# A change to a kernel

A Trainium2 kernel in raw Bass for eight cores. Each change is traced through the code before it is run; then its result is given, and at the end why.

## The inputs

The reference program's inputs, by name, type and shape, before any split over the cores:

~~~text
x: float32 [8, 128, 256]
ctx_2048: float32 [8, 128, 256]
mask_BxS2_bk0: bool [8, 128]
L0_xattn_W_qkv: float32 [768, 256]
L0_xattn_W_o: float32 [256, 256]
L0_xattn_beta_q: float32 []
L0_xattn_beta_k: float32 []
L0_xattn_gate: float32 []
L0_xattn_log_tau: float32 []
L0_ffn_gate_w: float32 [256, 8]
L0_ffn_w1: float32 [8, 256, 128]
L0_ffn_b1: float32 [8, 128]
L0_ffn_w2: float32 [8, 128, 256]
L0_ffn_b2: float32 [8, 256]
L0_ffn_shared_w1: float32 [256, 256]
L0_ffn_shared_b1: float32 [256]
L0_ffn_shared_w2: float32 [256, 256]
L0_ffn_shared_b2: float32 [256]
L1_xattn_Wq: float32 [256, 256]
L1_xattn_Wk: float32 [256, 256]
L1_xattn_Wv: float32 [256, 256]
L1_ffn_gate_w: float32 [8, 256]
L1_ffn_w1: float32 [8, 256, 176]
L1_ffn_w3: float32 [8, 256, 176]
L1_ffn_w2: float32 [8, 176, 256]
L1_ffn_sw1: float32 [256, 352]
L1_ffn_sw3: float32 [256, 352]
L1_ffn_sw2: float32 [352, 256]
L2_ffn_router_w: float32 [64, 256]
L2_ffn_gate_up_proj: float32 [64, 128, 256]
L2_ffn_down_proj: float32 [64, 256, 64]
L2_ffn_shared_gate_w: float32 [64, 256]
L2_ffn_shared_up_w: float32 [64, 256]
L2_ffn_shared_down_w: float32 [256, 64]
L2_ffn_shared_expert_gate_w: float32 [1, 256]
L3_xattn_Wh: float32 [2, 128, 128]
L3_xattn_wg_w: float32 [256, 256]
L3_xattn_wo_w: float32 [256, 256]
L3_xattn_gn_gamma: float32 [256]
L3_xattn_gn_beta: float32 [256]
L3_ffn_w_gate: float32 [256, 8]
L3_ffn_w_gate_up: float32 [8, 256, 256]
L3_ffn_w_down: float32 [8, 128, 256]
L3_ffn_w_sh_gate_up: float32 [256, 1024]
L3_ffn_w_sh_down: float32 [512, 256]
~~~

## The kernel

This version passes the check below. Parts that the changes do not touch are left out, as marked.

~~~python
from contextlib import ExitStack
import concourse.bass as bass
from concourse import mybir
F32 = mybir.dt.float32
F32R = mybir.dt.float32r
U8 = mybir.dt.uint8
ALU = mybir.AluOpType
ACT = mybir.ActivationFunctionType
AX = mybir.AxisListType
P = 128
D = 256
K = D // P
CORES = 8
B = 8
SQ = P // B
T = B * P
LN_EPS = 1e-5
RMS_EPS = 1e-6
GN_EPS = 1e-3
HEADS1 = 32
HD1 = D // HEADS1
G4 = 4 * HD1
GROUPS1 = D // G4
PAIR = 2 * SQ
STEP = 3 * SQ
HALF = HEADS1 // K
ROWS = P // 2
QUART = HALF // 2
TASKS = [(0, 1, True), (1, 1, True), (2, 1, True), (4, 1, False), (3, 1, True), (5, 1, False), (6, 2, False)]
TASK_BANKS = [0, 1, 0, 4, 1, 0, 1]
SORT_TASKS, GAP_TASK, END_TASK = [0, 1, 2], 3, 4
TASKS_AFTER = [[5], [6]]
TURNS_AFTER = [[], [0], [1], [2], [3]]
CENTRED_FIRST = 5
SUMS_AFTER = {0: (0, 3), 2: (3, 6), 3: (6, 8)}
CLIP = 54
NEG = -3.0e38
class Ffn:
    def __init__(self, experts, unit, shared, gate_rows, top, up, act, widths, shared_last=False):
        self.experts, self.gate_rows, self.top, self.up, self.act = experts, gate_rows, top, up, act
        rows = [(unit, e) for e in range(experts)]
        rows = rows + [(shared, experts)] if shared_last else [(shared, None)] + rows
        edges = [sum(u for u, _ in rows[:i]) for i in range(len(rows) + 1)]
        self.groups, at = [], 0
        for width in widths:
            cut = [(max(a, at), min(b, at + width), e) for a, b, (_, e) in zip(edges, edges[1:], rows)]
            self.groups.append(Group(up, at, width, [(a - at, b - a, e) for a, b, e in cut if b > a]))
            at += width
        assert at == edges[-1]
class Group:
    def __init__(self, up, first, width, segments):
        self.up, self.first, self.width, self.segments = up, first, width, segments
        self.chunks = [(a, min(P, width - a)) for a in range(0, width, P)]
        self.down_at = up * K * width
        self.down_cols = len(self.chunks) * D
        self.cols = self.down_at + self.down_cols
FFN = [
    Ffn(8, 128, 256, 8, 2, 1, ACT.Gelu, [256, 512, 384, 128]),
    Ffn(8, 176, 352, 8, 2, 2, ACT.Silu, [352, 512, 512, 256, 128]),
    Ffn(64, 64, 64, 65, 8, 2, ACT.Silu, [512] * 7 + [384, 192], shared_last=True),
    Ffn(8, 128, 512, 8, 2, 2, ACT.Silu, [512, 512, 384, 128]),
]
GROUPS = [g for f in FFN for g in f.groups]
BASE = [sum(len(f.groups) for f in FFN[:n]) for n in range(len(FFN) + 1)]
MAXW = 512
DOWNW = max(g.down_cols for g in GROUPS)
SPLIT0 = BASE[1]
POOL_SPLIT = [BASE[1], BASE[1] + 1, BASE[1] + 2]
UP_SEMS, DOWN_SLOTS = 8, 4
WARM_START = 6
WARM_SUM = [0, 0]
WARM_TURN = [0, 0, 5, 0, 1, 1, 3, 1]
WARM_TURNED = [1, 1, 1, 1, 1, 0, 1, 1]
WARM_QUERIES, WARM_GROUP_NORM = 1, 2
WH_AT = 3 * K * D
WHT_AT = WH_AT + K * P
GATE_AT = []
# ... lines 78 to 81 left out
REST_W = _at
F0_HIDDEN = sum(g.width for g in FFN[0].groups)
EARLY = 2 * K * D + 2 * K * D + F0_HIDDEN + 5 * B * HEADS1
RING, HIGHS = 12800, 8192
EARLY_AT = RING - EARLY
KF_AT = HIGHS - K * T - B * D
def places(sizes, room):
    spans, at = [], 0
    for n in sizes:
        at = 0 if at + n > room else at
        spans.append((at, at + n))
        at += n
    over = [max([j for j in range(i) if spans[j][0] < b and spans[j][1] > a], default=None) for i, (a, b) in enumerate(spans)]
    return spans, over
RING_SPANS, RING_OVER = places([g.down_at for g in GROUPS], RING)
HIGH_SPANS, HIGH_OVER = places([g.down_at for g in GROUPS[SPLIT0:]], HIGHS)
LATER_LOADS = sorted([(RING_OVER[g], 0, g) for g in range(11, len(GROUPS))] + [(g - DOWN_SLOTS + 2, 1, g) for g in range(8, len(GROUPS))])
SPLIT_BLOCKS = [2 * n + 1 for n in range(1, len(FFN))]
def program(nc, x_in, ident_in, coef_in, attn0_in, ctx_t, ctx_n, kv_in, rest_in, mask_in, b1_in, b2_in,
            gamma_in, beta_in, decay_in, headmask_in, w_in, out):
    with ExitStack() as ctx:
        def sb(name, shape, dt=F32):
            return ctx.enter_context(nc.sbuf_tensor(name, shape, dt))
        def sem(name):
            return ctx.enter_context(nc.semaphore(name))
# ... lines 107 to 112 left out
        ident = sb("ident", [P, P])
        spare = sb("spare", [P, P])
        early = ExitStack()
        def sb_early(name, shape):
            return early.enter_context(nc.sbuf_tensor(name, shape, F32))
# ... lines 118 to 123 left out
        with nc.sbuf_tensor("up_ring", [P, RING], F32) as up_ring:
# ... lines 125 to 127 left out
        turned_keys.enter_context(nc.sbuf_tensor("highs_only", [P, KF_AT], F32))
        kf = turned_keys.enter_context(nc.sbuf_tensor("kf", [P, B, D], F32))
        kt = turned_keys.enter_context(nc.sbuf_tensor("kt", [P, K, T], F32))
# ... lines 131 to 134 left out
        cn = sb("cn", [P, B, D + 1])
        rest_w = sb("rest_w", [P, REST_W])
        g3 = sb("g3", [P, 2, P])
        down_ring = sb("down_ring", [P, DOWN_SLOTS, DOWNW])
        b2 = sb("b2", [FFN[0].experts + 1, D])
        gb = sb("gb", [P, 2 * D])
        gam, bet = gb[:, 0:D], gb[:, D:2 * D]
        gb_row = sb("gb_row", [1, 2 * D])
        ones_r = sb("ones_r", [1, P], F32R)
        dec = sb("dec", [P, 2 * SQ])
        masku, maskf, maskb = sb("masku", [P, P], U8), sb("maskf", [P, P]), sb("maskb", [P, P])
        valid = sb("valid", [P, 1])
        rstd_s = sb("rstd_s", [P, 1])
        headmask = sb("headmask", [P, HALF + SQ])
        rowmask = sb("rowmask", [P, QUART])
        cvec, cwork = sb("cvec", [P, 4]), sb("cwork", [P, 8])
        qt = sb("qt", [P, K, P])
        qd = sb("qd", [P, K, B * STEP])
        ed = sb("ed", [P, B * STEP])
        sc, work, ex, ep = (sb(n, [P, P]) for n in ("sc", "work", "ex", "ep"))
        top, negm, esum, rsum = sb("top", [P, 56]), sb("negm", [P, 1]), sb("esum", [P, 1]), sb("rsum", [P, 1])
        avt = sb("avt", [P, K, P])
        with nc.sbuf_tensor("ksq", [P, B, D], F32) as ksq:
            pass
        v3 = sb("v3", [P, B, D])
        with nc.sbuf_tensor("wo_c", [P, K, D + 1], F32) as wo_c, nc.sbuf_tensor("shifted", [P, D + 1], F32) as shifted, \
                nc.sbuf_tensor("wbet_t", [P, K, P], F32) as wbet_t:
            pass
        vo = sb("vo", [P, B, GROUPS1, 2 * G4])
        qsq, qn = sb("qsq", [P, D]), sb("qn", [P, D])
        qss, q_y, q_a, q_b, q_h = (sb(n, [P, HEADS1]) for n in ("qss", "q_y", "q_a", "q_b", "q_h"))
        minus_means, wo_means = sb("minus_means", [P, B]), sb("wo_means", [P, K])
        rms_eps, unused = sb("rms_eps", [P, 1]), sb("unused", [P, 1])
        with nc.sbuf_tensor("b1_row", [1, F0_HIDDEN], F32) as b1_row:
            pass
        rr = sb("rr", [P, K, 2, 4, P])
        with nc.sbuf_tensor("avn", [P, D], F32) as avn:
            pass
        y1, r1 = sb("y1", [P, D]), sb("r1", [P, HEADS1])
        with nc.sbuf_tensor("b1_h", [1, F0_HIDDEN], F32R) as b1_h, nc.sbuf_tensor("b1_l", [1, F0_HIDDEN], F32R) as b1_l:
            pass
        phase1 = ExitStack()
        e1 = phase1.enter_context(nc.sbuf_tensor("e1", [P, 4, 512], F32))
        qx = phase1.enter_context(nc.sbuf_tensor("qx", [P, K, B // 2, QUART, 2 * SQ], F32))
# ... lines 179 to 182 left out
        a_own = sb("a_own", [P, 2 * P])
        a1, at = sb("a1", [P, 2 * SQ]), sb("at", [P, 2 * SQ])
        lg, le, gates, m8 = sb("lg", [P, 65]), sb("le", [P, 65]), sb("gates", [P, 65]), sb("m8", [P, 8])
        nlm, gsum, grec, gone = (sb(n, [P, 1]) for n in ("nlm", "gsum", "grec", "gone"))
        gt = sb("gt", [FFN[0].experts + 1, P])
        ps = ctx.enter_context(nc.psum_tensor("ps", [P, 8, 512], F32))
        ld_wo = sem("ld_wo")
        ld_ct, ld_kv = [sem(f"ld_ct{k}") for k in range(K)], [sem(f"ld_kv{k}") for k in range(K)]
        ld_x, ld_ident, ld_a0, ld_cn, ld_rest, ld_gates, ld_b1, ld_b2, ld_coef, ld_gb = (sem(n) for n in (
            "ld_x", "ld_ident", "ld_a0", "ld_cn", "ld_rest", "ld_gates", "ld_b1", "ld_b2", "ld_coef", "ld_gb"))
        ld_dec, ld_mask, ld_headmask = sem("ld_dec"), sem("ld_mask"), sem("ld_headmask")
        b1_hi, b1_lo, b1_ps, b1_ready, gb_ps, gb_ready = (sem(n) for n in (
            "b1_hi", "b1_lo", "b1_ps", "b1_ready", "gb_ps", "gb_ready"))
        up_loaded = [sem(f"up_loaded{s}") for s in range(UP_SEMS)]
        down_loaded = [sem(f"down_loaded{s}") for s in range(DOWN_SLOTS)]
        stored = sem("stored")
        const_ready, dve_step = sem("const_ready"), sem("dve_step")
        mv_ready, rstd_ready, xn_ready, x_added = (sem(n) for n in ("mv_ready", "rstd_ready", "xn_ready", "x_added"))
        spare_ready, ones_ready = sem("spare_ready"), sem("ones_ready")
        coef_exp, g3_ps, g3_ready = sem("coef_exp"), sem("g3_ps"), sem("g3_ready")
        xt_ps, xt_ready = [sem("xt_ps0"), sem("xt_ps1")], [sem("xt_ready0"), sem("xt_ready1")]
        qd_ready = [sem("qd_ready0"), sem("qd_ready1")]
        q_ps, z3_ps = [sem("q_ps0"), sem("q_ps1")], [sem("z3_ps0"), sem("z3_ps1")]
        sc_ps = sem("sc_ps")
        negm_ready, ex_ready, ep_ready, ept_ps, ed_ready = (sem(n) for n in (
            "negm_ready", "ex_ready", "ep_ready", "ept_ps", "ed_ready"))
        v3_ps, v3_ready, diag_zero = sem("v3_ps"), sem("v3_ready"), sem("diag_zero")
        kss_ready, key_roots, xth_ps = sem("kss_ready"), sem("key_roots"), sem("xth_ps")
        qss_ready, qrs_ready = sem("qss_ready"), sem("qrs_ready")
        avn_ready, avt_ps = sem("avn_ready"), sem("avt_ps")
        av_ps, y_ps = sem("av_ps"), sem("y_ps")
# ... lines 214 to 232 left out
        def rest(n, k):
            return rest_w[:, (n * K + k) * D:(n * K + k + 1) * D]
        w_out = rest_w[:, 2 * K * D:3 * K * D].rearrange("p (k d) -> p k d", k=K)
        def router(n, k):
            a = GATE_AT[n] + k * FFN[n].gate_rows
            return rest_w[:, a:a + FFN[n].gate_rows]
        def weights(g, a, b):
            first = RING_SPANS[g][0]
            return up_ring[:, first + a:first + b]
        def low_halves(g, a, b):
            first = RING_SPANS[g][0]
            return low_ring[:, first + a:first + b]
        def highs(g, a, b):
            first = HIGH_SPANS[g - SPLIT0][0]
            return high_ring[:, first + a:first + b]
        def halves_of(g):
            n = GROUPS[g].down_at
            return (0, n // 2), (n // 2, n)
        def loaded(g):
            return up_loaded[g % UP_SEMS], 16 * (g // UP_SEMS + 1)
        def lows(g):
            return len([i for i in range(SPLIT0, g + 1) if i not in POOL_SPLIT])
        def pool_lows(g):
            return len([i for i in range(SPLIT0, g + 1) if i in POOL_SPLIT])
        def row_spans(group):
            full = sum(P for _, size in group.chunks if size == P)
            spans = [(group.width - full, slice(full, full + P))] if full < group.width else []
            return spans + ([(P, slice(0, full))] if full else [])
        def xt_count(block):
            return block + 1 if block < 4 else block
        def keys(b):
            return slice(b * P, (b + 1) * P)
        def batches(j):
            b, n, _ = TASKS[j]
            return slice(b, b + n)
        def tasks_for(first, end):
            return max(j for j, (b, n, _) in enumerate(TASKS) if b < end and b + n > first) + 1
        def with_values(j):
            return len([t for t in TASKS[:j + 1] if t[2]])
        def own(windows):
            if len(windows.shape) == 3:
                return windows.rearrange("p k (b t) -> p k b t", t=STEP)[:, :, :, 0:SQ]
            return windows.rearrange("p (b t) -> p b t", t=STEP)[:, :, 0:SQ]
        def window(b):
            a = b * STEP - b % 2 * SQ
            return slice(a, a + PAIR)
        def pair(b):
            return slice(b // 2 * PAIR, (b // 2 + 1) * PAIR)
        UNITS = [(c, w) for c in range(K) for w in range(B // 2)]
        def mixed(c, r):
            return (rr[:, c, r, :, :].rearrange("p h (b t) -> p h b t", t=SQ),
                    ps[:, 4 + 2 * c + r, :].rearrange("p (b h t) -> p h b t", b=B, h=4))
        LAST_UNIT = len(UNITS) - 1
        def unit_heads(u):
            return [slice(0, QUART), slice(QUART, HALF)] if u == LAST_UNIT else [slice(0, HALF)]
        def score_banks(u):
            return 2 * (u % 2)
        def mixes(c, r):
            return 4 * c + 4 + (r if c == K - 1 else 0)
        B1_BANKS = [(0, slice(1024, F0_HIDDEN)), (1, slice(0, 512)), (4, slice(512, 1024))]
        GATE_BANK, UP_BANK, HT_BANK, Y_BANK, X_BANK = 0, 2, 4, 6, 7
        Q_BANKS, AV_BANKS, Z_BANKS = [2, 5], [5, 3], [0, 3]
        TOKEN_BANKS = [UP_BANK, X_BANK]
        HEAD_BANKS, TURN_BANKS, OUT_BANK = [2, 5], [5, 3], 1
# ... lines 297 to 299 left out
        def _(sp):
            sp.dma_start(x[:, :], x_in).then_inc(ld_x, 16)
            sp.dma_start(ident[:, :], ident_in).then_inc(ld_ident, 16)
            sp.dma_start(attn0_w[:, 0, :, :].rearrange("p k d -> p (k d)"), attn0_in[:, 0:K * D]).then_inc(ld_a0, 16)
            for k in range(K):
                sp.dma_start(ct[:, k, :], ctx_t[k * P:(k + 1) * P, :]).then_inc(ld_ct[k], 16)
            for k in range(K):
                sp.dma_start(kv_w[:, k, :], kv_in[:, k * 2 * D:(k + 1) * 2 * D]).then_inc(ld_kv[k], 16)
            sp.dma_start(cn[:, :, 0:D], ctx_n.rearrange("b p d -> p b d")).then_inc(ld_cn, 16)
            sp.dma_start(attn0_w[:, 1, :, :].rearrange("p k d -> p (k d)"), attn0_in[:, K * D:2 * K * D]).then_inc(ld_wo, 16)
            sp.dma_start(rest_w[:, GATE_AT[0]:], rest_in[:, GATE_AT[0]:]).then_inc(ld_gates, 16)
            KV_AT = EARLY_AT + 2 * K * D + F0_HIDDEN
            def load_up(g):
                n, (a, b) = GROUPS[g].down_at, RING_SPANS[g]
                if RING_OVER[g] is not None:
                    sp.wait_ge(up_ps, RING_OVER[g] + 1)
                if b > EARLY_AT:
                    sp.wait_ge(y_ps, 1)
                if b > EARLY_AT + 2 * K * D:
                    sp.wait_ge(z_ready, SPLIT0)
                if b > KV_AT:
                    sp.wait_ge(vals_ps, 2)
                if b > KV_AT + 2 * K * D:
                    sp.wait_ge(sk_ready, 2 * len(UNITS) if b > RING - B * HEADS1 else 1)
                sp.dma_start(weights(g, 0, n), w_in[g][:, 0:n]).then_inc(loaded(g)[0], 16)
            def load_down(g):
                a, n, last = GROUPS[g].down_at, GROUPS[g].down_cols, g - DOWN_SLOTS
                if last >= 0:
                    sp.wait_ge(dn_ps, last + 1)
                sp.dma_start(down_ring[:, g % DOWN_SLOTS, 0:n], w_in[g][:, a:a + n]).then_inc(down_loaded[g % DOWN_SLOTS], 16)
            load_up(0)
            load_up(1)
            load_down(0)
            sp.dma_start(b2[:, :], b2_in).then_inc(ld_b2, 16)
            load_up(2)
            load_down(1)
            load_up(3)
            load_down(2)
            load_up(4)
            sp.dma_start(rest_w[:, 0:GATE_AT[0]], rest_in[:, 0:GATE_AT[0]]).then_inc(ld_rest, 16)
            sp.dma_start(headmask[:, :], headmask_in).then_inc(ld_headmask, 16)
            load_down(3)
            load_up(5)
            sp.dma_start(masku[:, :], mask_in).then_inc(ld_mask, 16)
            sp.dma_start(dec[:, :], decay_in).then_inc(ld_dec, 16)
            sp.dma_start(gb_row[:, 0:D], gamma_in.rearrange("(o c) -> o c", o=1)).then_inc(ld_gb, 16)
            sp.dma_start(gb_row[:, D:2 * D], beta_in.rearrange("(o c) -> o c", o=1)).then_inc(ld_gb, 16)
            load_up(6)
            load_up(7)
            load_down(4)
            load_down(5)
            load_up(8)
            load_down(6)
            load_down(7)
            load_up(10)
            load_up(9)
            for _, second, g in LATER_LOADS:
                if second:
                    load_down(g)
                else:
                    load_up(g)
            sp.wait_ge(x_added, 4)
            sp.dma_start(out, x[:, :]).then_inc(stored, 16)
            sp.wait_ge(stored, 16)
        @block_.gpsimd
        def _(pool):
            pool.memset(mhalf[:, :], -0.5).then_inc(const_ready, 1)
            pool.memset(rms_eps[:, :], RMS_EPS).then_inc(const_ready, 1)
            pool.wait_ge(const_ready, 2)
            pool.memset(qd[:, :, :], 0.0).then_inc(diag_zero, 1)
            def power(block):
                pool.wait_ge(mv_ready, block + 1)
                pool.tensor_tensor(rstd[:, :], var_eps[:, :], mhalf[:, :], ALU.pow).then_inc(rstd_ready, 1)
            def key_squares(j):
                pool.wait_ge(kf_ready, j + 1)
                pool.tensor_tensor(ksq[:, batches(j), :], kf[:, batches(j), :], kf[:, batches(j), :], ALU.mult).then_inc(ksq_ready, 1)
            power(0)
            pool.memset(ed[:, :], 0.0).then_inc(diag_zero, 1)
            pool.memset(vo[:, :, :, G4:2 * G4], 1.0).then_inc(const_ready, 1)
            for j in SORT_TASKS:
                key_squares(j)
            power(1)
            for j in range(len(SORT_TASKS), len(TASKS)):
                key_squares(j)
            def low_up(g):
                for p, (a, b) in enumerate(halves_of(g)):
                    pool.wait_ge(wup_hi, 2 * (g - SPLIT0) + 1 + p)
                    last = pool.tensor_tensor(low_halves(g, a, b), weights(g, a, b), highs(g, a, b).bitcast(F32), ALU.subtract)
                last.then_inc(wup_rest, 1)
            power(2)
            pool.wait_ge(kt_ps, B // 2)
            pool.wait_ge(qn_ready, 1)
            for g in POOL_SPLIT:
                low_up(g)
            for block in (3, 4, 5, 6):
                power(block)
            pool.wait_ge(gn_ready, 1)
            pool.tensor_tensor(rstd[:, :], var_eps[:, :], mhalf[:, :], ALU.pow).then_inc(gnr_ready, 1)
            power(7)
        @block_.tensor
        def _(pe):
            def stay_busy(steps, bank=X_BANK):
                for _ in range(steps):
                    pe.matmul(ps[:, bank, 0:P], spare[:, :], spare[:, :], start=True, stop=True)
            def turn(block):
                stay_busy(WARM_TURN[block], bank=UP_BANK + 1 if block == 2 else X_BANK)
                for k in range(K):
                    half = xn[:, k * P:(k + 1) * P]
                    pe.wait_ge(xn_ready, 2 * block + k + 1)
                    pe.transpose(ps[:, TOKEN_BANKS[k], 0:P], half, ident[:, :]).then_inc(xt_ps[k], 1)
                    if block in SPLIT_BLOCKS:
                        last = pe.transpose(ps[:, HT_BANK, k * P:(k + 1) * P], half, ident[:, :])
                if block in SPLIT_BLOCKS:
                    last.then_inc(xth_ps, 1)
                stay_busy(WARM_TURNED[block], bank=HT_BANK + 1 if block == 3 else UP_BANK + 1)
            def tokens(block, k):
                pe.wait_ge(xt_ready[k], xt_count(block))
                return xt[:, k, :]
            def project(dst, w, source):
                for k in range(K):
                    last = pe.matmul(dst, source(k), w(k), start=k == 0, stop=k == K - 1)
                return last
            def own_products(dst, weights, moving, steps, ready=()):
                for k in range(steps):
                    if k:
                        for signal in ready:
                            pe.wait_ge(*signal)
                    for i in range(2):
                        for b in range(i, B, 2):
                            last = pe.matmul(dst(pair(b)), weights(k, window(b)), moving(k, b),
                                             start=i == 0 and k == 0, stop=i == 1 and k == steps - 1)
                return last
            def own_keys(bank, ready=()):
                return own_products(lambda rows: ps[rows, bank, 0:P], lambda k, c: qd[:, k, c],
                                    lambda k, b: ct[:, k, keys(b)], K, ready)
            def own_context(bank, width):
                return own_products(lambda rows: ps[rows, bank, 0:width], lambda _, c: ed[:, c], lambda _, b: cn[:, b, 0:width], 1)
            def residual(block):
                if block:
                    pe.wait_ge(x_added, block)
                else:
                    pe.wait_ge(ld_x, 16)
                pe.matmul(ps[:, Y_BANK, 0:D], ident[:, :], x[:, :], start=True, stop=False)
            def centred_residual(block, width):
                pe.wait_ge(xn_ready, 2 * block + 2)
                pe.matmul(ps[:, Y_BANK, 0:width], ident[:, :], xn[:, 0:width], start=True, stop=False)
            def keys_values(j, steps=range(K)):
                b, n, values = TASKS[j]
# ... lines 448 to 463 left out
            def key_turns(w):
                pe.wait_ge(kf_ready, tasks_for(2 * w, 2 * w + 2))
                if w == 0:
                    pe.wait_ge(gt_ready, 1)
                else:
                    pe.wait_ge(kt_ready, w)
                for k in range(K):
                    for t in range(2):
                        last = pe.transpose(ps[:, X_BANK, (2 * k + t) * P:(2 * k + t + 1) * P],
                                            kf[:, 2 * w + t, k * P:(k + 1) * P], ident[:, :])
                last.then_inc(kt_ps, 1)
            def bias_rows():
                pe.wait_ge(ones_ready, 1)
                for halves, row in ((b1_hi, b1_h), (b1_lo, b1_l)):
                    for i, (bank, c) in enumerate(B1_BANKS):
                        pe.wait_ge(halves, i + 1)
                        last = pe.matmul(ps[:, bank, 0:c.stop - c.start], ones_r[:, :], row[:, c], start=row is b1_h, stop=row is b1_l)
                        if row is b1_l:
                            last.then_inc(b1_ps, 1)
            def attend0():
                pe.wait_ge(spare_ready, 1)
                stay_busy(WARM_START)
                pe.wait_ge(ld_ident, 16)
                turn(0)
                bias_rows()
                pe.wait_ge(ld_a0, 16)
                for e in range(K):
                    for k in range(K):
                        last = pe.matmul(ps[:, Q_BANKS[e], 0:P], attn0_w[:, 0, k, e * P:(e + 1) * P], tokens(0, k),
                                         start=k == 0, stop=k == K - 1)
                    last.then_inc(q_ps[e], 1)
                pe.wait_ge(ld_ct[0], 16)
                pe.wait_ge(qd_ready[0], 1)
                own_keys(3, ready=[(ld_ct[1], 16), (qd_ready[1], 1)]).then_inc(sc_ps, 1)
                for j in SORT_TASKS:
                    keys_values(j)
                pe.wait_ge(ep_ready, 1)
                pe.transpose(ps[:, 5, 0:P], ep[:, :], ident[:, :]).then_inc(ept_ps, 1)
                keys_values(GAP_TASK, steps=[0])
                pe.wait_ge(ld_cn, 16)
                pe.wait_ge(ed_ready, 1)
# ... lines 505 to 511 left out
                for k in range(K):
                    pe.wait_ge(av_ready[k], 1)
                    last = pe.matmul(ps[:, Y_BANK, 0:D], avt[:, k, :], attn0_w[:, 1, k, :], start=False, stop=k == K - 1)
                last.then_inc(y_ps, 1)
                keys_values(END_TASK)
# ... lines 517 to 540 left out
            def hidden_turn(g):
                pe.wait_ge(h_ready, g + 1)
                if g >= 2:
                    pe.wait_ge(ht_ready, g - 1)
                for a, size in GROUPS[g].chunks:
                    last = pe.transpose(ps[0:size, HT_BANK + g % 2, a:a + P], hid[:, g % 2, a:a + size], ident[:, :])
                last.then_inc(ht_ps, 1)
            def down(g, first, last_group):
                group, slot = GROUPS[g], g % DOWN_SLOTS
                pe.wait_ge(ht_ready, g + 1)
                pe.wait_ge(down_loaded[slot], 16 * (g // DOWN_SLOTS + 1))
                for c, (a, size) in enumerate(group.chunks):
                    last = pe.matmul(ps[:, Y_BANK, 0:D], ht[0:size, g % 2, a:a + P], down_ring[0:size, slot, c * D:(c + 1) * D],
                                     start=first and c == 0, stop=last_group and c == len(group.chunks) - 1)
                last.then_inc(dn_ps, 1)
            def experts(n):
# ... lines 557 to 571 left out
                for i in range(count + 2):
# ... lines 573 to 584 left out
                    if n == 0 and i == 1:
                        pe.wait_ge(ld_b2, 16)
                        pe.wait_ge(gt_ready, 1)
                        pe.matmul(ps[:, Y_BANK, 0:D], gt[:, :], b2[:, :], start=False, stop=False)
                    if n == 0 and i < len(TURNS_AFTER):
                        for w in TURNS_AFTER[i]:
# ... lines 591 to 593 left out
            def values3(b):
                for h in range(2):
                    at_ = (b % 2) * D + h * P
                    last = pe.matmul(ps[:, V3_BANKS[b // 2], at_:at_ + P], ct[:, h, keys(b)],
                                     rest_w[:, WH_AT + h * P:WH_AT + (h + 1) * P], start=True, stop=True)
                if b % 2:
                    last.then_inc(v3_ps, 1)
            def attend1():
# ... lines 602 to 605 left out
                def values(b):
                    last = project(ps[:, 4 + (b - B // 2) // 2, b % 2 * D:(b % 2 + 1) * D], lambda k: kv_w[:, k, D:2 * D],
                                   lambda k: ct[:, k, keys(b)])
                    if b % 2:
                        last.then_inc(vals_ps, 1)
# ... lines 611 to 614 left out
                for k in range(K):
                    last = pe.transpose(ps[:, Y_BANK, k * P:(k + 1) * P], qn[:, k * P:(k + 1) * P], ident[:, :])
                last.then_inc(qnt_ps, 1)
                values(B - 1)
                def scores(u):
                    c, w = UNITS[u]
                    pe.wait_ge(kt_ready, w + 1)
                    pe.wait_ge(qx_ready, u + 1)
                    if u >= 2:
                        pe.wait_ge(sk_ready, 2 * (u - 1))
                    for t in range(2):
                        for r in range(2):
                            rows = slice(r * ROWS, (r + 1) * ROWS)
                            last = pe.matmul(ps[:, score_banks(u) + r, t * QUART * SQ:(t + 1) * QUART * SQ], kt[rows, c, keys(2 * w + t)],
                                             qx[rows, c, w, :, t * SQ:(t + 1) * SQ], start=True, stop=True)
                    last.then_inc(s1_ps, 1)
                def mix(u):
# ... lines 632 to 636 left out
                    for r in range(2):
                        if r < len(unit_heads(u)):
                            pe.wait_ge(e1_ready, u + r + 1)
                        for t in range(2):
                            b = 2 * w + t
                            for s in range(2):
                                a = t * HALF * SQ + (2 * r + s) * 4 * SQ
                                last = pe.matmul(ps[2 * G4 * s:2 * G4 * (s + 1), 4 + 2 * c + r, b * 4 * SQ:(b + 1) * 4 * SQ],
                                                 vo[:, b, 4 * c + 2 * r + s, :], e1[:, u % 4, a:a + 4 * SQ],
                                                 start=True, stop=True)
                        if r + 1 == 2 or u == LAST_UNIT:
                            last.then_inc(o1_ps, 1)
                def output_turn(c, r):
                    pe.wait_ge(mixed_out[r], c + 1)
                    for h in range(4):
                        last = pe.transpose(ps[:, 4 + 2 * c + r, h * P:(h + 1) * P], rr[:, c, r, h, :], ident[:, :])
                    last.then_inc(rrt_ps, 1)
# ... lines 654 to 665 left out
            def attend2():
                pe.wait_ge(ld_gb, 32)
                pe.matmul(ps[:, 0, :], spare[0:1, :], gb_row[:, :], start=True, stop=True).then_inc(gb_ps, 1)
                turn(4)
                pe.wait_ge(qd_ready[0], 2)
# ... lines 671 to 678 left out
                pe.wait_ge(centred, B)
                own_context(Y_BANK, D + 1).then_inc(y_ps, 1)
            def retain():
                for h in range(2):
                    wt = rest_w[:, WHT_AT + h * P:WHT_AT + (h + 1) * P]
                    last = pe.matmul(ps[:, 5, h * P:(h + 1) * P], wt, wt, start=True, stop=True)
                last.then_inc(g3_ps, 1)
                turn(6)
                pe.wait_ge(g3_ready, 1)
                for h in range(2):
                    pe.matmul(ps[:, Z_BANKS[h], 0:P], g3[:, h, :], tokens(6, h), start=True, stop=True).then_inc(z3_ps[h], 1)
                pe.matmul(ps[:, 1, 0:D], xt[:, 0, :], rest(1, 0), start=True, stop=False)
                for h in range(2):
                    pe.wait_ge(qd_ready[h], 3)
                    own_products(lambda rows: ps[rows, HEAD_BANKS[h], 0:P], lambda _, c: qd[:, h, c],
                                 lambda _, b: ct[:, h, keys(b)], 1).then_inc(a_ps, 1)
                pe.matmul(ps[:, 1, 0:D], xt[:, 1, :], rest(1, 1), start=False, stop=True).then_inc(wg_ps, 1)
                for h in range(2):
                    if h == 0:
                        pe.wait_ge(ld_headmask, 16)
                    pe.wait_ge(a_ready, h + 1)
                    last = pe.matmul(ps[:, 3, h * SQ:(h + 1) * SQ], a_own[:, h * P:(h + 1) * P], headmask[:, HALF:HALF + SQ],
                                     start=True, stop=True)
                last.then_inc(at_ps, 1)
                pe.wait_ge(offset_ready, 2)
# ... lines 704 to 717 left out
                for k in range(K):
                    last = pe.matmul(ps[:, Y_BANK, 0:D + 1], wbet_t[:, k, :], wo_c[:, k, :], start=False, stop=k == K - 1)
                last.then_inc(shift_ps, 1)
                for k in range(K):
# ... lines 722 to 736 left out
        def _(act):
            def copy(dst, src):
                return act.activation(dst, src, ACT.Copy)
            def keys_values(j):
                b, n, values = TASKS[j]
                act.wait_ge(kv_ps, j + 1)
                copy(kf[:, batches(j), :].rearrange("p b d -> p (b d)"), ps[:, TASK_BANKS[j], 0:n * D]).then_inc(kf_ready, 1)
                if j == 0:
                    act.wait_ge(const_ready, 3)
                if values:
                    copy(vo[:, b, :, 0:G4], ps[:, TASK_BANKS[j], D:2 * D].rearrange("p (g e) -> p g e", e=G4)).then_inc(vo_ready, 1)
            def key_copy(w):
                act.wait_ge(kt_ps, w + 1)
                copy(kt[:, :, 2 * w * P:2 * (w + 1) * P],
                     ps[:, X_BANK, :].rearrange("p (k t) -> p k t", k=K)).then_inc(kt_ready, 1)
            def mixed_copy(c, r):
                act.wait_ge(o1_ps, mixes(c, r))
                copy(*mixed(c, r)).then_inc(mixed_out[r], 1)
            def x_copy(block):
                act.wait_ge(xn_ready, 2 * (block + 1))
                copy(x[:, :], ps[:, Y_BANK, 0:D]).then_inc(x_added, 1)
            def table(function):
                act.activation(unused[:, :], rms_eps[:, :], function)
            def centre(rows):
                act.wait_ge(av_ps, 1)
                act.wait_ge(means_ready, 1)
                for b in range(rows.start, rows.stop):
                    act.activation(cn[:, b, 0:D], cn[:, b, 0:D], ACT.Identity, bias=minus_means[:, b:b + 1]).then_inc(centred, 1)
            def weights_out(n):
                act.wait_ge(ept_ps, n)
                if n == 1:
                    act.wait_ge(diag_zero, 2)
                copy(own(ed[:, :]), ps[:, 5, 0:P].rearrange("p (b t) -> p b t", t=SQ)).then_inc(ed_ready, 1)
            def high_up(g, parts=(0, 1)):
                act.wait_ge(*loaded(g))
                if HIGH_OVER[g - SPLIT0] is not None:
                    act.wait_ge(up_ps, SPLIT0 + HIGH_OVER[g - SPLIT0] + 1)
                elif HIGH_SPANS[g - SPLIT0][1] > KF_AT:
                    act.wait_ge(kt_ps, B // 2)
                    act.wait_ge(ksq_ready, len(TASKS))
                for a, b in [halves_of(g)[p] for p in parts]:
                    copy(highs(g, a, b), weights(g, a, b)).then_inc(wup_hi, 1)
            def values3(w):
                act.wait_ge(v3_ps, w + 1)
                copy(v3[:, 2 * w:2 * w + 2, :], ps[:, V3_BANKS[w], :].rearrange("p (b d) -> p b d", b=2)).then_inc(v3_ready, 1)
# ... lines 782 to 826 left out
                        group = GROUPS[g]
                        act.wait_ge(ht_ps, g + 1)
                        if g >= 2:
                            act.wait_ge(dn_ps, g - 1)
                        for rows, c in row_spans(group):
                            last = copy(ht[0:rows, g % 2, c], ps[0:rows, HT_BANK + g % 2, c])
                        last.then_inc(ht_ready, 1)
                    if n and i < count - 1 and g0 + i + 4 < len(GROUPS):
                        high_up(g0 + i + 4)
                if n and g0 + count + 3 < len(GROUPS):
                    high_up(g0 + count + 3)
            def first_groups(n):
                high_up(BASE[n])
                high_up(BASE[n] + 1)
            act.dma_start(b1_row[:, :], b1_in.rearrange("(o c) -> o c", o=1)).then_inc(ld_b1, 16)
            act.dma_start(cvec[:, :], coef_in.rearrange("(o c) -> o c", o=1).broadcast_to([P, 4])).then_inc(ld_coef, 16)
            act.wait_ge(ld_b1, 16)
            for _, c in B1_BANKS:
                copy(b1_h[:, c], b1_row[:, c]).then_inc(b1_hi, 1)
            for i, (bank, c) in enumerate(B1_BANKS):
                act.wait_ge(b1_ps, i + 1)
                copy(b1[:, c], ps[:, bank, 0:c.stop - c.start]).then_inc(b1_ready, 1)
            act.wait_ge(ld_coef, 16)
            act.activation(cwork[:, 0:1], cvec[:, 2:3], ACT.Exp, scale=-1.0)
            act.activation(cwork[:, 1:2], cvec[:, 3:4], ACT.Exp).then_inc(coef_exp, 1)
            act.wait_ge(negm_ready, 1)
            act.activation(ex[:, :], sc[:, :], ACT.Exp, bias=negm[:, :]).then_inc(ex_ready, 1)
            act.wait_ge(const_ready, 2)
            table(ACT.Gelu)
            for j in SORT_TASKS[:-1]:
                keys_values(j)
            weights_out(1)
            keys_values(SORT_TASKS[-1])
            act.wait_ge(avt_ps, 1)
            copy(avt[:, 0, :], ps[:, AV_BANKS[0], 0:P]).then_inc(av_ready[0], 1)
            centre(slice(0, CENTRED_FIRST))
            x_copy(1)
            keys_values(GAP_TASK)
            keys_values(END_TASK)
            experts(0)
            def values(i):
                b = B // 2 + 2 * i
                act.wait_ge(vals_ps, i + 1)
                copy(vo[:, b:b + 2, :, 0:G4].rearrange("p b g e -> p (b g) e"),
                     ps[:, 4 + i, :].rearrange("p (g e) -> p g e", e=G4)).then_inc(vo_ready, 1)
# ... lines 872 to 916 left out
            act.wait_ge(shift_ps, 1)
            copy(shifted[:, :], ps[:, Y_BANK, 0:D + 1]).then_inc(shift_ready, 1)
            experts(3)
        @block_.vector
        def _(dve):
            steps = [0]
            def step(instruction):
                instruction.then_inc(dve_step, 1)
                steps[0] += 1
                return steps[0]
            def after(instruction):
                dve.wait_ge(dve_step, step(instruction))
            def moments(src):
                after(dve.bn_stats(stat[:, 0:6], src))
                after(dve.bn_aggr(mv[:, :], stat[:, 0:6]))
            def norm(block):
                done = {1: (y_ps, 1), 2: (dn_ps, BASE[1]), 4: (dn_ps, BASE[2]), 6: (dn_ps, BASE[3])}
                src = x[:, :]
                if block in done:
                    dve.wait_ge(*done[block])
                    src = ps[:, Y_BANK, 0:D]
                elif block:
                    dve.wait_ge(x_added, block)
# ... lines 940 to 948 left out
            def diagonal(banks, done, count):
                for k in range(K):
                    dve.wait_ge(done[k], count)
                    dve.tensor_copy(own(qd[:, k, :]), ps[:, banks[k], 0:P].rearrange("p (b t) -> p b t", t=SQ)).then_inc(
                        qd_ready[k], 1)
            def turned(block):
                for k in range(K):
                    dve.wait_ge(xt_ps[k], block + 1)
                    dve.tensor_copy(xt[:, k, :], ps[:, TOKEN_BANKS[k], 0:P]).then_inc(xt_ready[k], 1)
            def key_squares(first, end):
                dve.wait_ge(ksq_ready, tasks_for(first, end))
                dve.tensor_reduce(kss[:, first * HEADS1:end * HEADS1], ksq[:, first:end, :].rearrange("p b (n d) -> p (b n) d", d=HD1),
                                  AX.X, ALU.add).then_inc(kss_ready, 1)
            def attend0():
                norm(0)
                turned(0)
                for i, (_, c) in enumerate(B1_BANKS):
                    dve.wait_ge(b1_hi, i + 1)
                    dve.tensor_tensor(b1_l[:, c], b1_row[:, c], b1_h[:, c].bitcast(F32), ALU.subtract).then_inc(b1_lo, 1)
                dve.wait_ge(diag_zero, 1)
                diagonal(Q_BANKS, q_ps, 1)
                dve.wait_ge(coef_exp, 1)
                after(dve.tensor_scalar(cwork[:, 2:3], cwork[:, 0:1], 1.0, None, ALU.add))
                step(dve.reciprocal(cwork[:, 3:4], cwork[:, 2:3]))
                after(dve.tensor_tensor(cwork[:, 4:5], cvec[:, 0:1], cvec[:, 1:2], ALU.subtract))
                after(dve.scalar_tensor_tensor(cwork[:, 5:6], cwork[:, 4:5], cwork[:, 3:4], cvec[:, 1:2], ALU.mult, ALU.add))
                after(dve.tensor_scalar(cwork[:, 7:8], cwork[:, 5:6], cwork[:, 1:2], D ** -0.5, ALU.mult, ALU.mult))
                dve.wait_ge(rstd_ready, 1)
                dve.wait_ge(sc_ps, 1)
                after(dve.tensor_scalar(sc[:, :], ps[:, 3, 0:P], cwork[:, 7:8], rstd[:, :], ALU.mult, ALU.mult))
                after(dve.max(top[:, 0:8], sc[:, :]))
                dve.tensor_scalar(negm[:, :], top[:, 0:1], -1.0, None, ALU.mult).then_inc(negm_ready, 1)
                for r in range(1, (CLIP + 7) // 8):
                    after(dve.match_replace(work[:, :], top[:, 8 * r - 8:8 * r], (sc if r == 1 else work)[:, :], NEG))
                    after(dve.max(top[:, 8 * r:8 * r + 8], work[:, :]))
                dve.wait_ge(ex_ready, 1)
                dve.scalar_tensor_tensor(ep[:, :], sc[:, :], top[:, CLIP - 1:CLIP], ex[:, :], ALU.is_ge, ALU.mult).then_inc(ep_ready, 1)
# ... lines 986 to 1035 left out
            def hidden(n, g):
# ... lines 1037 to 1042 left out
                if group.up == 2 and len(group.segments) > 1 and all(n_ == size for _, n_, _ in group.segments):
# ... lines 1044 to 1046 left out
                    v = ps[:, UP_BANK + g % 2, 0:group.width]
                    step(dve.tensor_tensor(wide(v), wide(v), some.unsqueeze(2).broadcast_to([P, len(group.segments), size]), ALU.mult))
                    dve.wait_ge(s_ready, g + 1)
                    dve.wait_ge(dve_step, steps[0])
# ... lines 1051 to 1065 left out
            def low_up(g, parts=(0, 1)):
                for p in parts:
                    dve.wait_ge(wup_hi, 2 * (g - SPLIT0) + 1 + p)
                    a, b = halves_of(g)[p]
                    last = dve.tensor_tensor(low_halves(g, a, b), weights(g, a, b), highs(g, a, b).bitcast(F32), ALU.subtract)
                if parts[-1] == 1:
                    last.then_inc(wup_lo, 1)
            def experts(n):
# ... lines 1074 to 1126 left out
                if n == 3:
                    dve.wait_ge(dn_ps, g0 + count)
                    dve.scalar_tensor_tensor(x[:, :], ps[:, Y_BANK, 0:D], offset, xn[:, 0:D], ALU.add, ALU.add).then_inc(x_added, 1)
            def attend1():
                norm(2)
# ... lines 1132 to 1144 left out
                dve.scalar_tensor_tensor(qn[:, :].rearrange("p (n d) -> p n d", d=HD1),
                                         ps[:, 2, 0:D].rearrange("p (n d) -> p n d", d=HD1), rstd[:, :],
                                         q_y[:, :].unsqueeze(2).broadcast_to([P, HEADS1, HD1]), ALU.mult, ALU.mult).then_inc(qn_ready, 1)
                dve.wait_ge(qnt_ps, 1)
                def queries(u):
                    c, w = UNITS[u]
                    a = c * P + 2 * w * SQ
                    dve.tensor_tensor(qx[:, c, w, :, :], ps[:, Y_BANK, a:a + 2 * SQ].unsqueeze(1).broadcast_to([P, QUART, 2 * SQ]),
                                      rowmask[:, :].unsqueeze(2).broadcast_to([P, QUART, 2 * SQ]), ALU.mult).then_inc(qx_ready, 1)
                def scaled(u):
                    c, w = UNITS[u]
# ... lines 1156 to 1161 left out
                    for r in range(2):
                        heads = slice(r * QUART, (r + 1) * QUART)
                        dve.tensor_tensor(dst[:, :, heads, :],
                                          ps[:, score_banks(u) + r, 0:2 * QUART * SQ].rearrange("p (b n t) -> p b n t", b=2, t=SQ),
                                          norms[:, :, heads].unsqueeze(3).broadcast_to([P, 2, QUART, SQ]),
                                          ALU.mult).then_inc(sk_ready, 1)
                def mixed_copy(c, r):
                    dve.wait_ge(o1_ps, mixes(c, r))
                    dve.tensor_copy(*mixed(c, r)).then_inc(mixed_out[r], 1)
# ... lines 1171 to 1182 left out
                    def heads(r, s):
                        parts = ps[:, 4 + 2 * c + r, s * G4:]
                        return bass.AP(tensor=parts.tensor, offset=parts.offset,
                                       ap=[list(parts.ap[0]), [2 * G4, 2], [P + HD1, 4], [1, HD1]])
                    def recips(r):
                        return r1[:, 16 * c + 8 * r:16 * c + 8 * r + 8].rearrange("p (g h) -> p g h", h=4)
# ... lines 1189 to 1201 left out
            def attend2():
# ... lines 1203 to 1208 left out
                after(dve.scalar_tensor_tensor(sc[:, :], ps[:, 4, 0:P], rstd_s[:, :], maskb[:, :], ALU.mult, ALU.add))
                dve.tensor_reduce(negm[:, :], sc[:, :], AX.X, ALU.max, negate=True).then_inc(negm_ready, 1)
                low_up(BASE[2] + 2, parts=[1])
                dve.wait_ge(ex_ready, 2)
# ... lines 1213 to 1216 left out
                for c in (slice(0, P), slice(P, D + 1)):
                    dve.scalar_tensor_tensor(xn[:, c], ps[:, Y_BANK, c], rsum[:, :], xn[:, c], ALU.mult, ALU.add).then_inc(xn_ready, 1)
            def retain():
                norm(6)
# ... lines 1221 to 1224 left out
                after(dve.tensor_scalar(wo_c[:, :, D], wo_means[:, :], 1.0 / D, None, ALU.mult))
                dve.tensor_tensor(wo_c[:, :, 0:D], w_out, wo_c[:, :, D].unsqueeze(2).broadcast_to([P, K, D]), ALU.subtract).then_inc(wo_ready, 1)
                dve.wait_ge(at_ps, 1)
                dve.wait_ge(ld_dec, 16)
# ... lines 1229 to 1248 left out
                for c in (slice(0, P), slice(P, D + 1)):
                    dve.scalar_tensor_tensor(xn[:, c], ps[:, OUT_BANK, c], rstd[:, :], shifted[:, c], ALU.mult, ALU.add).then_inc(xn_ready, 1)
            dve.memset(spare[:, :], 1.0).then_inc(spare_ready, 1)
            dve.wait_ge(spare_ready, 1)
            dve.tensor_copy(ones_r[:, :], spare[0:1, :]).then_inc(ones_ready, 1)
            dve.wait_ge(ld_x, 16)
            attend0()
# ... lines 1256 to 1262 left out
def halves(m):
    import numpy as np
    return np.concatenate([m[k * P:(k + 1) * P] for k in range(K)], axis=1)
def pack(firsts, second):
    import numpy as np
    width = second.shape[0]
    rows = -(-width // P) * P
    second = np.concatenate([second, np.zeros((rows - width, D), np.float32)], axis=0)
    return np.concatenate([halves(m) for m in firsts] + [second[r:r + P] for r in range(0, rows, P)], axis=1)
def decay_table():
    import numpy as np
    gam = 1.0 - 2.0 ** (-5.0 - np.arange(2, dtype=np.float64))
    s, t = np.arange(P)[:, None], np.arange(P)[None, :]
    d = np.where(t <= s, gam[:, None, None] ** (t - s), 0.0)
    d = d / np.sqrt(d.sum(axis=-1))[:, None, :] / np.sqrt(float(P))
    return np.ascontiguousarray(d.transpose(1, 0, 2).astype(np.float32))
def kernel(**inputs):
# ... lines 1280 to 1284 left out
    def units(w):
        return w.transpose(1, 0, 2).reshape(w.shape[1], -1)
# ... lines 1287 to 1325 left out
        own = slice(c * SQ, (c + 1) * SQ)
# ... lines 1327 to 1329 left out
    ap = {k: nc.dram_tensor(k, v.shape, mybir.dt.from_np(v.dtype), kind="ExternalInput").ap() for k, v in maps[0].items()}
    ws = [ap.pop(f"w{n}_in") for n in range(len(w))]
    out = nc.dram_tensor("y_out", (P, D), F32, kind="ExternalOutput").ap()
# ... lines 1333 to 1336 left out
~~~

## The check

Each version is built for the chip and then run in the instruction-level simulator with its race detector on. The run must end, and the outputs must be finite and agree with the reference within bounds. A version can fail by a data race, a semaphore race, a deadlock, NaN or inf, wrong values, a read of memory that it has not written, or a refusal by the build. The simulator fills memory that was never written with NaN and refuses most reads of bytes that still belong to an earlier tile.

## Change 1, to the kernel above

~~~diff
--- before.py
+++ after.py
@@ -147,7 +147,8 @@
         rstd_s = sb("rstd_s", [P, 1])
         headmask = sb("headmask", [P, HALF + SQ])
         rowmask = sb("rowmask", [P, QUART])
-        cvec, cwork = sb("cvec", [P, 4]), sb("cwork", [P, 8])
+        cvec, cvec_row, cwork = sb("cvec", [P, 4]), sb("cvec_row", [1, 4]), sb("cwork", [P, 8])
+        first_words = sb("first_words", [16, 6])
         qt = sb("qt", [P, K, P])
         qd = sb("qd", [P, K, B * STEP])
         ed = sb("ed", [P, B * STEP])
@@ -195,7 +196,7 @@
             "b1_hi", "b1_lo", "b1_ps", "b1_ready", "gb_ps", "gb_ready"))
         up_loaded = [sem(f"up_loaded{s}") for s in range(UP_SEMS)]
         down_loaded = [sem(f"down_loaded{s}") for s in range(DOWN_SLOTS)]
-        stored = sem("stored")
+        stored, ld_first, coef_ps, coef_ready = sem("stored"), sem("ld_first"), sem("coef_ps"), sem("coef_ready")
         const_ready, dve_step = sem("const_ready"), sem("dve_step")
         mv_ready, rstd_ready, xn_ready, x_added = (sem(n) for n in ("mv_ready", "rstd_ready", "xn_ready", "x_added"))
         spare_ready, ones_ready = sem("spare_ready"), sem("ones_ready")
@@ -360,6 +361,7 @@
                     load_up(g)
             sp.wait_ge(x_added, 4)
             sp.dma_start(out, x[:, :]).then_inc(stored, 16)
+            sp.wait_ge(ld_first, 48)
             sp.wait_ge(stored, 16)
         @block_.gpsimd
         def _(pool):
@@ -486,6 +488,8 @@
                 pe.wait_ge(ld_ident, 16)
                 turn(0)
                 bias_rows()
+                pe.wait_ge(ld_coef, 16)
+                pe.matmul(ps[:, Y_BANK, 0:4], spare[0:1, :], cvec_row[:, :], start=True, stop=True).then_inc(coef_ps, 1)
                 pe.wait_ge(ld_a0, 16)
                 for e in range(K):
                     for k in range(K):
@@ -839,14 +843,17 @@
                 high_up(BASE[n])
                 high_up(BASE[n] + 1)
             act.dma_start(b1_row[:, :], b1_in.rearrange("(o c) -> o c", o=1)).then_inc(ld_b1, 16)
-            act.dma_start(cvec[:, :], coef_in.rearrange("(o c) -> o c", o=1).broadcast_to([P, 4])).then_inc(ld_coef, 16)
+            act.dma_start(cvec_row[:, :], coef_in.rearrange("(o c) -> o c", o=1)).then_inc(ld_coef, 16)
+            act.dma_start(first_words[:, 0:2], attn0_in[0:P:8, 0:2]).then_inc(ld_first, 16)
+            act.dma_start(first_words[:, 2:4], ctx_t[0:D:16, 0:2]).then_inc(ld_first, 16)
+            act.dma_start(first_words[:, 4:6], kv_in[0:P:8, 0:2]).then_inc(ld_first, 16)
             act.wait_ge(ld_b1, 16)
             for _, c in B1_BANKS:
                 copy(b1_h[:, c], b1_row[:, c]).then_inc(b1_hi, 1)
             for i, (bank, c) in enumerate(B1_BANKS):
                 act.wait_ge(b1_ps, i + 1)
                 copy(b1[:, c], ps[:, bank, 0:c.stop - c.start]).then_inc(b1_ready, 1)
-            act.wait_ge(ld_coef, 16)
+            act.wait_ge(coef_ready, 1)
             act.activation(cwork[:, 0:1], cvec[:, 2:3], ACT.Exp, scale=-1.0)
             act.activation(cwork[:, 1:2], cvec[:, 3:4], ACT.Exp).then_inc(coef_exp, 1)
             act.wait_ge(negm_ready, 1)
@@ -965,8 +972,11 @@
                 for i, (_, c) in enumerate(B1_BANKS):
                     dve.wait_ge(b1_hi, i + 1)
                     dve.tensor_tensor(b1_l[:, c], b1_row[:, c], b1_h[:, c].bitcast(F32), ALU.subtract).then_inc(b1_lo, 1)
+                dve.wait_ge(coef_ps, 1)
+                dve.tensor_copy(cvec[:, :], ps[:, Y_BANK, 0:4]).then_inc(coef_ready, 1)
                 dve.wait_ge(diag_zero, 1)
                 diagonal(Q_BANKS, q_ps, 1)
+                dve.wait_ge(coef_ready, 1)
                 dve.wait_ge(coef_exp, 1)
                 after(dve.tensor_scalar(cwork[:, 2:3], cwork[:, 0:1], 1.0, None, ALU.add))
                 step(dve.reciprocal(cwork[:, 3:4], cwork[:, 2:3]))
~~~

### Trace

1. The hunks in order.
 - SBUF: `cvec_row` [1, 4] and `first_words` [16, 6] join `cvec` and `cwork`.
 - Semaphores: `ld_first`, `coef_ps`, `coef_ready` join `stored`.
 - SP: `sp.wait_ge(ld_first, 48)` after the output store is issued.
 - PE `attend0`: after `bias_rows()`, a wait on `ld_coef` 16 and a matmul into `ps[:, Y_BANK, 0:4]` (bank 6), incrementing `coef_ps`.
 - ACT: the broadcast load of `cvec` becomes a load of `cvec_row`; three loads fill `first_words` columns 0:2, 2:4 and 4:6; the wait before the two Exp activations moves from `ld_coef` to `coef_ready`.
 - DVE `attend0`: waits `coef_ps`, copies bank 6 columns 0:4 to `cvec`, increments `coef_ready`; later waits `coef_ready` itself.

2. Space and aliasing. The new tensors need 16 and 24 bytes per partition, and the full total cannot be formed because several allocations are left out. Are the overlays disturbed? `ksq` under `v3`, `b1_row` under `rr`, `b1_h`/`b1_l` under `e1` and `qx` are all opened and closed after the new lines, so each pair moves together. The early buffers inside the ring tail are allocated before them. `cvec_row` and `first_words` go through `sb`, which holds them to the end of `ctx`, so neither lies over another tensor. Only the small growth remains as a space question.

3. The `first_words` loads. `attn0_in[0:P:8, 0:2]` takes rows 0, 8, ..., 120: 16 rows of 2. `ctx_t[0:D:16, 0:2]` takes rows 0, 16, ..., 240: 16 rows, and `ctx_t` has K * P = 256 rows as the SP loads use it. `kv_in[0:P:8, 0:2]` is 16 rows again. Each destination is [16, 2], and the columns are disjoint. The last dimension is a contiguous 8-byte run; the source row step lies on the DRAM side, so the rule that SBUF partitions come from dim 0 is kept. A cast would be illegal from ACT, but SP already loads these same inputs without a cast into tensors used as F32, and `first_words` is F32. No printed line reads `first_words`.

4. `ld_first` collects three completions of 16. Can a wait pass early, as the Trainium skill warns for DMAs that share a semaphore? The only wait is for 48, the sum of all three, so no subset meets it. It follows the output store's issue and feeds nothing back to ACT. The three loads wait on nothing, so SP cannot stick there.

5. The row load and matmul. `cvec_row` is written by the ACT DMA that increments `ld_coef` by 16, and `pe.wait_ge(ld_coef, 16)` precedes the read. The stationary operand `spare[0:1, :]` is [1, 128], set to 1.0 by DVE; `pe.wait_ge(spare_ready, 1)` stands at the head of `attend0`. The moving operand is [1, 4], the output [128, 4], 16 bytes in one bank. Both operands are F32 and start at partition 0. Contraction over one row gives 1.0 times each coefficient on every partition, which is what the old broadcast gave. `start=True, stop=True` makes it an overwrite, so stale bits do not enter.

6. Is bank 6 free at that point? `turn(0)` uses banks 6 nowhere: `TOKEN_BANKS` are 2 and 7, its busy matmul 3. `bias_rows` uses 0, 1 and 4. `norm(0)` reads `x` rather than bank 6, since block 0 is not in `done`. The following Q matmuls write 2 and 5, scores go to 3, and `TASK_BANKS` are 0, 1 and 4. No other engine has a printed access to bank 6 during the DVE copy.

7. Could the next PE write of bank 6, the residual, overwrite the coefficients while DVE still reads them? The exact residual call is in the left-out lines 505 to 511 of `attend0`; no printed line before them calls it. PE passes `pe.wait_ge(ep_ready, 1)` before that point. `ep_ready` is incremented by DVE late in `attend0`, after `dve.wait_ge(coef_ready, 1)`, which is met only by completion of the copy. The path copy, `coef_ready`, DVE wait, `ep_ready`, PE wait covers the write-after-read, and residual's `start=True` then overwrites the coefficients. The `y_ps` matmul with `start=False` comes after that.

8. Deadlock, by following the queues. ACT issues its loads, waits `ld_b1`, then increments `b1_hi` three times. DVE runs `norm(0)`, `turned(0)`, then three subtractions, each after `b1_hi` i + 1, incrementing `b1_lo` to 3. PE has by then finished `turn(0)`, whose `xt_ps` increments release `turned(0)`; `bias_rows` needs `b1_hi` 3 and `b1_lo` 3, both available. PE then waits only for a DMA and issues the coefficient matmul. DVE's `coef_ps` wait follows its last `b1_lo`, so it withholds nothing PE needs. ACT copies `b1` after `b1_ps` 1, 2, 3, and then waits `coef_ready`.

9. Does the DVE wait ahead of `diagonal` hold back anything needed for `coef_ps`? PE's `tokens(0, k)` needs `xt_ready`, given earlier in `turned(0)`; the coefficient matmul does not need `qd_ready`. After the copy, DVE does both diagonals, waits `coef_ready` and `coef_exp`. ACT gives `coef_exp` after `coef_ready` alone. There is no cycle.

10. Readers of `cvec`. ACT reads columns 2 and 3 after `coef_ready` 1. DVE reads columns 0 and 1 in the subtract and column 1 in `scalar_tensor_tensor`; both follow `dve.wait_ge(coef_ready, 1)`. That order matters because the Trainium skill states that the DVE drain does not make a same-engine read after write safe, and here the semaphore supplies it. The two waiters share a single increment with no clear, so the count is unambiguous. The write of `cvec` is its first, with no earlier reader.

11. Operand legality of the copy: a VectorE read of fp32 PSUM into fp32 SBUF, one tensor input, 4 columns. Precision: the F32 product with 1.0 is the same form as the `gb_row` matmul in `attend2`, on plain F32 and not F32R, so coefficients are not reduced to the shorter type that made `b1` need its high and low parts.

12. Weighing: the riskiest new access is the DVE read of bank 6 before the residual reuses the bank, closed by `dve.wait_ge(coef_ready, 1)` ahead of `ep_ready`. The unseen residual position, the uncounted space and the builder's acceptance of stepped DRAM slices leave small doubts; no fault follows from the printed lines. The forecast is a pass.

Verdict before the run: it passes the check (chance of passing: 88 in 100).

### Result

The version passed the check. It also gave the right result on a Trainium2 chip.

## Why change 1 passed

A near version failed with a semaphore race:

~~~text
SemaphoreRace: The program ends on core 0 but no engine of the core is ordered after these semaphore increments. Wait for each on core 0 before the program ends (a plain Pool drain also waits for Pool's own DMAs):
  semaphore $137 ld_first: Activation (I-1233) (incremented it to 16), Activation (I-1234) (incremented it to 32), Activation (I-1235) (incremented it to 48)
~~~

From that version to this one:

~~~diff
--- before.py
+++ after.py
@@ -362,4 +362,5 @@
             sp.wait_ge(x_added, 4)
             sp.dma_start(out, x[:, :]).then_inc(stored, 16)
+            sp.wait_ge(ld_first, 48)
             sp.wait_ge(stored, 16)
         @block_.gpsimd
~~~

The easiest place to break is the end of the program. ACT issues three loads into `first_words`, each with `.then_inc(ld_first, 16)`, and no printed instruction reads that tensor, so no consumer ever needs a wait on them. The one line that orders any engine after these increments is `sp.wait_ge(ld_first, 48)`.

The near version differs by that line alone. Its message says that the program ends while no engine is ordered after the increments of `ld_first` to 16, 32 and 48, and it lists three Activation instructions, I-1233, I-1234 and I-1235: the three loads. The deciding rule comes from the message: some engine of the core must be ordered after each DMA's increment before the program ends. With all three sharing one semaphore, only the full 48 covers them; the Trainium skill's DMA page says that an intermediate count does not tell which bytes have landed.

The other risk is the coefficient path through `ps[:, Y_BANK, 0:4]`. `pe.wait_ge(ld_coef, 16)` orders the matmul after the row load, `coef_ps` orders the copy after the matmul, and `coef_ready` is waited for by both ACT and DVE before they read `cvec`. The later `ep_ready` comes after that DVE wait.

The trace in hindsight. The forecast was right. Steps 5 to 10 close the coefficient path with the lines that order it. Step 4 finds that "The only wait is for 48, the sum of all three", and 3 × 16 = 48 holds, but it asks only whether the wait could pass early or stick; it does not say that a run without it fails at program end, which the near version shows. Step 2 holds in "`b1_h`/`b1_l` under `e1` and `qx`": `y1` and `r1` are allocated before that pair is opened and closed, and `e1` and `qx` are the next tensors allocated after it. Step 7 rests partly on left-out lines for the residual's place, and step 2 on an uncounted space total. The pass settles the doubts over space and stepped DRAM slices for this version; the chip run gave the right result too.

To carry over. When a change adds DMAs whose destination nobody reads, check that some engine still waits for their full summed semaphore count before the program ends.
